# A change to a kernel

A Trainium2 kernel in raw Bass for eight cores. Each change is traced through the code before it is run; then its result is given, and at the end why.

## The inputs

From the reference program:

~~~python
kernel_name = 'mk_audio_tower_d1_tok_audfeat1024_r4_edd173'
~~~

The reference program's inputs, by name, type and shape, before any split over the cores:

~~~text
x: float32 [128, 250, 256]
L0_tok_w: float32 [256, 256]
L0_attn_time_maa_x: float32 [256]
L0_attn_time_maa_wkvrg: float32 [5, 256]
L0_attn_tm_w1: float32 [256, 160]
L0_attn_tm_w2: float32 [5, 32, 256]
L0_attn_time_decay: float32 [256]
L0_attn_td_w1: float32 [256, 64]
L0_attn_td_w2: float32 [64, 256]
L0_attn_time_faaaa: float32 [16, 16]
L0_attn_Wr: float32 [256, 256]
L0_attn_Wk: float32 [256, 256]
L0_attn_Wv: float32 [256, 256]
L0_attn_Wg: float32 [256, 256]
L0_attn_Wo: float32 [256, 256]
L0_attn_ln_w: float32 [256]
L0_attn_ln_b: float32 [256]
L0_ffn_combine_weights: float32 [2048, 8]
L0_ffn_top_idx: int32 [512, 8]
L0_ffn_W1: float32 [8, 256, 1024]
L0_ffn_b1: float32 [8, 1024]
L0_ffn_W2: float32 [8, 1024, 256]
L0_ffn_b2: float32 [8, 256]
~~~

## The kernel

This version passes the check below. Parts that the changes do not touch are left out, as marked.

~~~python
from contextlib import ExitStack
import concourse.bass as bass
from concourse import mybir
F32 = mybir.dt.float32
I32 = mybir.dt.int32
BF16 = mybir.dt.bfloat16
ALU = mybir.AluOpType
ACT = mybir.ActivationFunctionType
AX_X = mybir.AxisListType.X
P = 128
C = 256
NC = C // P
T = 125
B = 128
NCORES = 8
BL = B // NCORES
EPS = 1e-5
SIZES = (4, 4, 4, 4)
NG = len(SIZES)
assert sum(SIZES) == BL
STARTS = tuple(sum(SIZES[:g]) * T for g in range(NG))
GB = max(SIZES)
GT = GB * T
K = 16
HEADS = P // K
LORA = 32
NMIX = 5
DW = 64
UNITS = NC * K
BATCH = 4
BATCHES = UNITS // BATCH
QUAD = 32
VREP_RING, RING, RS_RING = 4, 4, 10
PADS, MADE = 3, 6
E, CAP, FF, NTOK = 8, 512, 1024, 2048
NF = FF // P
TPE = CAP // P
NQ = E * NF
HID_RING, H_BANKS = 4, 2
EARLY = 5
MOE = "moe"
MSEQ = -(-NTOK // T)
MFULL = MSEQ // NCORES
MT = MFULL * T + NTOK - (MSEQ - 1) * T
MTILES = -(-MT // P)
PLACES = 104
PASSES = -(-MT // PLACES)
assert PLACES <= P
assert MSEQ == NCORES * MFULL + 1 and MT <= STARTS[NG - 2]
COL = {"maa_x": 0, "maa": NC, "decay": NC * 6, "u": NC * 7, "ln_w": NC * 8, "ln_b": NC * 9}
NPAR = NC * 10
AHEAD_SLOT = {"tok0": 17, "tok1": 18, "mean": 21, "var": 25}
AHEAD_STEP = {"diff": 10, "gate": 20, "cent": 23, "xn": 28, "sx": 28, "xxx": 30}
SOONER = {1: 8}
FRONT_SLOT = {"m": 0, "m4": 1, "td": 6, "ww0": 8, "ww1": 8, "k0": 10, "k1": 11, "v0": 13, "v1": 14, "r0": 15, "r1": 16,
              "g0": 22, "g1": 23,
              **{f"delta{f}{c}": (3, 5, 7, 9, 12)[f] for f in range(NMIX) for c in range(NC)}}
RUK_SLOT = {"ruk0": 24, "ruk1": 26}
SCAN_SLOT = {"var0": 27}
TAIL_SLOT = {"var1": 9, "out0": 18, "out1": 20}
TAKE_0, TAKE_1 = 23, 7
YLAG = 5
FRONT_BANKS, TAIL_BANKS = 5, 1
NORM_WALK, FIRST_STEP_WALK, STEP_LAG = NG, NG + 1, -2
NORM_SLOT = {"mean": 2, "var": 7, "turn0": 14, "turn1": 15, "turn2": 16}
GATHER_AT, TAKE_STEP, SCATTER_AT, LISTS_STEP = 1, 2, 4, 1
MATCH_STEP = 5
LAYER_LAG = 2
STEPS, STEP_SLOTS = 1, 1
def walks():
    def at(g):
        return g if 0 <= g < NG else None
    return [(at(s + 1), at(s), at(s - 1), at(s - 2)) for s in range(-1, NG + 3)]
def steps_of(n, u):
    at = (n - FIRST_STEP_WALK) * UNITS + u - STEP_LAG
    return [q for q in range(at * STEPS // STEP_SLOTS, (at + 1) * STEPS // STEP_SLOTS) if 0 <= q < NQ]
def ahead_at(step, g):
    return (AHEAD_SLOT | AHEAD_STEP)[step] - SOONER.get(g, 0)
def pe_uses(kind):
    uses = []
# ... lines 81 to 101 left out
FRONT_TURN = {(use, g): n for n, (_, _, use, g) in enumerate(pe_uses("front"))}
TAIL_TURN = {(use, g): n for n, (_, _, use, g) in enumerate(pe_uses("tail"))}
def value_of(u):
    return u % BATCH * (K // BATCH) + u % K // BATCH
def lora_rows(f):
    first = f * LORA if f < NMIX - 1 else (f - 1) * LORA
    return slice(first, first + LORA)
def wait(eng, sem, value):
    if value > 0:
        eng.wait_ge(sem, value)
def tower(nc, d):
    with ExitStack() as ctx:
        def sb(name, shape, dt=F32):
            return ctx.enter_context(nc.sbuf_tensor(name, shape, dt))
        def ps(name):
            return ctx.enter_context(nc.psum_tensor(name, [P, 512], F32))
        def sem(name):
            return ctx.enter_context(nc.semaphore(name))
# ... lines 120 to 132 left out
        ahead_buf = sb("ahead_buf", [P, 6 * NC * GT])
        def ahead_part(first, chunks):
            return ahead_buf[:, first * GT:(first + chunks) * GT].rearrange("p (c n) -> p c n", n=GT)
        x_in = ahead_part(0, 2 * NC)
# ... lines 137 to 139 left out
        h2 = ahead_part(5 * NC, NC)
        h_res = sb("h_res", [P, 3, NC, GT])
        rstd = sb("rstd", [P, GT])
        xn = sb("xn", [P, NC, GB, T + 1])
        sx = sb("sx", [P, NC, GT])
        m_buf = sb("m_buf", [P, 3 * GT])
        m_a, m_b, td_h = (m_buf[:, n * GT:(n + 1) * GT] for n in range(3))
        x_f = sb("x_f", [P, NMIX, NC, GT])
        rk = m_buf[:, 0:NC * GT].rearrange("p (c n) -> p c n", n=GT)
        w_s = sb("w_s", [P, 2, NC, GB, T])
        k_s = sb("k_s", [P, 2, NC, GT])
        r_s = sb("r_s", [P, 2, NC, GB, T])
        v_f = sb("v_f", [P, 2, NC, GT])
        gate = sb("gate", [P, 2, NC, GT])
        y_now = sb("y_now", [P, 2, NC, GT])
        vrep = sb("vrep", [P, VREP_RING, GT])
        state = sb("state", [P, RING, GT + 1])
        rs = sb("rs", [P, RS_RING, GT])
        y = sb("y", [P, 2, NC, GT])
        y_sq = sb("y_sq", [P, NC, GT])
        params = sb("params", [P, NPAR])
        ident = sb("ident", [P, P])
        slots = sb("slots", [P, P])
        slot_col = sb("slot_col", [P, 1])
        b1 = sb("b1", [P, E, NF])
        b2 = sb("b2", [E, C])
        h_moe = sb("h_moe", [P, NC, MT])
        idx = sb("idx", [P, E * TPE], I32)
        idx_f = sb("idx_f", [P, E * TPE])
        row_of = sb("row_of", [P, E, E], BF16)
        pos8 = sb("pos8", [E, MT])
        scale8 = sb("scale8", [E, MT])
        pos_t = sb("pos_t", [P, MTILES, E])
        most8 = sb("most8", [E, 1])
        most = sb("most", [1, 1])
        overflow = sb("overflow", [1, 1], I32)
        x_rows = sb("x_rows", [P, MTILES, C])
        flat_f = x_f[:].rearrange("p f c n -> p (f c n)")
        same = flat_f[:, 0:E * TPE * MT // 2].bitcast(BF16).rearrange("p (t n) -> p t n", n=MT)
        flat_gate = gate[:].rearrange("p a c n -> p (a c n)")
        ids = flat_gate[:, 0:MT]
        own_w, present, places, ones8 = (flat_gate[0:E, (n + 1) * MT:(n + 2) * MT] for n in range(4))
        w2 = ahead_buf[:, 0:2 * NF * C].rearrange("p (s n c) -> p s n c", s=2, n=NF)
        moe_cent, moe_sq, moe_xn = (ahead_buf[:, 2 * NF * C + n * NC * MT:2 * NF * C + (n + 1) * NC * MT]
                                    .rearrange("p (c n) -> p c n", n=MT) for n in range(3))
        scale_wide, pos_wide = (t.rearrange("p s n -> p (s n)").rearrange("p (s n) -> p s n", s=2)
                                for t in (moe_cent, moe_sq))
        w1 = flat_f[:, 0:2 * NC * FF].rearrange("p (s c f) -> p s c f", s=2, c=NC)
        hid = flat_f[:, 2 * NC * FF:2 * NC * FF + HID_RING * PLACES].rearrange("p (s n) -> p s n", s=HID_RING)
        x_got = m_buf[:, 0:2 * NC * PLACES].rearrange("p (s n) -> p s n", s=2)
        o_rows = m_buf[:, 2 * C:4 * C].rearrange("p (s n) -> p s n", s=2)
        pick = sx[:].rearrange("p c n -> p (c n)")[:, 0:2 * MTILES * PLACES] \
            .rearrange("p (s j n) -> p s j n", s=2, j=MTILES)
        spread = xn[:].rearrange("p c b t -> p (c b t)")[:, 0:2 * MT].rearrange("p (s n) -> p s n", s=2)
        front_bank = [ps(f"front{n}") for n in range(FRONT_BANKS)]
        tail_bank = [ps(f"tail{n}") for n in range(TAIL_BANKS)]
        y_ps = ps("y_ps")
        kv = ps("kv")
        h_banks, o_bank, sum_banks = front_bank[0:H_BANKS], front_bank[2], front_bank[3:5]
        params_ready = sem("params_ready")
        lists_ready = sem("lists_ready")
        biases_ready = sem("biases_ready")
        picks_made = sem("picks_made")
        same_ready = sem("same_ready")
        counted = sem("counted")
        count_step = sem("count_step")
        pos_ready = sem("pos_ready")
        turned = sem("turned")
        turned_read = sem("turned_read")
        flag_ready = sem("flag_ready")
        moe_squared = sem("moe_squared")
# ... lines 211 to 215 left out
        h_filled = sem("h_filled")
        hid_ready = sem("hid_ready")
        hid_used = sem("hid_used")
        o_ready = sem("o_ready")
        lists_wide = [sem(f"lists_wide{n}") for n in range(2)]
        spread_made = sem("spread_made")
        outputs_padded = sem("outputs_padded")
        scattered = sem("scattered")
# ... lines 224 to 232 left out
        w_v_ready = sem("w_v_ready")
        front_filled = [sem(f"front_filled{n}") for n in range(FRONT_BANKS)]
        front_read = [sem(f"front_read{n}") for n in range(FRONT_BANKS)]
        tail_filled = [sem(f"tail_filled{n}") for n in range(TAIL_BANKS)]
        tail_read = [sem(f"tail_read{n}") for n in range(TAIL_BANKS)]
        x_loaded = sem("x_loaded")
        diff_ready = sem("diff_ready")
        gated = sem("gated")
        h_ready = sem("h_ready")
        res_ready = sem("res_ready")
        squared = sem("squared")
        rstd_ready = sem("rstd_ready")
        xn_ready = sem("xn_ready")
        sx_ready = sem("sx_ready")
        xxx_ready = sem("xxx_ready")
        xf_ready = sem("xf_ready")
        xw_ready = sem("xw_ready")
        decay_ready = sem("decay_ready")
        r_copied = sem("r_copied")
        vrep_loaded = [sem(f"vrep_loaded{n}") for n in range(VREP_RING)]
        kv_ready = sem("kv_ready")
        v_stored = [[sem(f"v_stored{n}{c}") for c in range(NC)] for n in range(2)]
        scanned = sem("scanned")
        rs_ready = sem("rs_ready")
        y_part = sem("y_part")
        y_read = sem("y_read")
        y_squared = sem("y_squared")
        yrstd_ready = sem("yrstd_ready")
        yn_ready = sem("yn_ready")
        affine_ready = sem("affine_ready")
        z_ready = sem("z_ready")
        stored = sem("stored")
        x_dram = d["x"].rearrange("a (c p) n -> p (a c) n", p=P)
        out_dram = d["out"].rearrange("(c p) n -> p c n", p=P)
        def place(use, g):
            if (use, g) in FRONT_TURN:
                turn, n = divmod(FRONT_TURN[use, g], FRONT_BANKS)
                return front_bank[n], turn, front_filled[n], front_read[n]
            turn, n = divmod(TAIL_TURN[use, g], TAIL_BANKS)
            return tail_bank[n], turn, tail_filled[n], tail_read[n]
        def bank_of(use, g):
            return place(use, g)[0]
        def read_sem(use, g):
            return place(use, g)[3]
        def free(eng, use, g):
            _, turn, _, read = place(use, g)
            wait(eng, read, turn)
        def filled(eng, use, g):
            _, turn, fill, _ = place(use, g)
            wait(eng, fill, turn + 1)
        def was_read(eng, use, g):
            _, turn, _, read = place(use, g)
            wait(eng, read, turn + 1)
        def cols(g):
            return MT if g == MOE else SIZES[g] * T
        def by_seq(ap):
            return ap.rearrange("p (b t) -> p b t", t=T)
        def moe_cols(g):
            return min(max(MT - STARTS[g], 0), cols(g))
        def stores(count):
            return sum(moe_cols(g) < cols(g) for g in range(max(count, 0)))
        w1_dram = d["W1"].rearrange("e (c p) f -> e p c f", p=P)
        w2_dram = d["W2"].rearrange("e (n p) c -> e p n c", p=P)
        def rows_of(j):
            return min(P, MT - j * P)
        def load_w1(eng, e):
            eng.dma_start(w1[:, e % 2], w1_dram[e % E]).then_inc(w_loaded[e % 2], 16)
        def load_w2(eng, e):
            eng.dma_start(w2[:, e % 2], w2_dram[e % E]).then_inc(w_loaded[e % 2], 16)
        def load_lists(eng, e):
            for wide, source in ((scale_wide, scale8), (pos_wide, pos8)):
                eng.dma_start(wide[:, e % 2, :],
                              source[e % E:e % E + 1, :].unsqueeze(1).to_broadcast([1, P, MT])) \
                    .then_inc(lists_wide[e % 2], 16)
        def if_overflow(engine):
            engine.wait_ge(flag_ready, 1)
            return engine.If(engine.value_load(overflow[0:1, 0:1], min_val=0, max_val=1) > 0)
        block = ctx.enter_context(nc.Block())
        def each_slot(eng_slot):
            for n, stages in enumerate(walks()):
                for u in range(UNITS):
                    eng_slot(n, u, *stages)
        def load_x(eng, g):
            eng.dma_start(x_in[:, :, 0:cols(g)], x_dram[:, :, STARTS[g]:STARTS[g] + cols(g)]).then_inc(x_loaded, 16)
        def load_square(eng, tile, name, done):
            eng.dma_start(tile[:], d[name].rearrange("(c p) n -> p c n", p=P)).then_inc(done, 16)
        SMALL = 1 + NMIX + 2 + 4
        def make_diff(engine, g):
            engine.tensor_tensor(diff[:, :, 0:cols(g)], x_in[:, 0:NC, 0:cols(g)], x_in[:, NC:2 * NC, 0:cols(g)],
                                 ALU.subtract).then_inc(diff_ready, 1)
        def make_sx(engine, g):
            for c in range(NC):
                last = engine.tensor_tensor(by_seq(sx[:, c, 0:cols(g)]), xn[:, c, 0:SIZES[g], 0:T],
                                            xn[:, c, 0:SIZES[g], 1:T + 1], ALU.subtract)
            last.then_inc(sx_ready, 1)
        @block.sync
        def _(sp):
# ... lines 330 to 342 left out
            sp.dma_start(slots[:], d["slots"]).then_inc(biases_ready, 16)
            sp.dma_start(slot_col[:], d["slot_col"]).then_inc(biases_ready, 16)
            sp.dma_start(b1[:], d["b1"].rearrange("p (e n) -> p e n", e=E)).then_inc(biases_ready, 16)
            sp.dma_start(b2[:], d["b2"]).then_inc(biases_ready, 16)
            def spread_values(u, g):
                c, v = u // K, value_of(u)
                if u % K == 0:
                    sp.wait_ge(v_stored[g % 2][c], 16 * (g // 2 + 1))
                wait(sp, kv_ready, g * UNITS + u - VREP_RING + 1)
                rows = d["v_rows"][g % 2, c, v * HEADS:(v + 1) * HEADS, 0:cols(g)]
                sp.dma_start(vrep[:, u % VREP_RING, 0:cols(g)], rows.unsqueeze(0).to_broadcast([K, HEADS, cols(g)])) \
                    .then_inc(vrep_loaded[u % VREP_RING], 16)
            def slot(n, u, ahead, front, scan, tail):
                if scan is not None:
                    spread_values(u, scan)
                if n == NORM_WALK and u == 8:
                    sp.wait_ge(xn_ready, NG)
                    sp.wait_ge(res_ready, NG)
                    filled(sp, "m4", NG - 1)
                    for e in range(2):
# ... lines 363 to 379 left out
            sp.wait_ge(moe_summed, NC)
            sp.dma_start(out_dram[:, :, 0:MT], h_moe[:]).then_inc(moe_stored, 16)
            sp.wait_ge(moe_stored, 16)
        @block.tensor
        def _(pe):
            pe.wait_ge(made, MADE)
            pe.wait_ge(tok_ready, 16)
            def dense(use, g, weights, moving):
                bank, _, fill, _ = place(use, g)
                free(pe, use, g)
                for i in range(NC):
                    last = nc.tensor.matmul(bank[:, 0:cols(g)], weights(i), moving(i)[:, 0:cols(g)],
                                            start=(i == 0), stop=(i == NC - 1))
                last.then_inc(fill, 1)
            def single(use, g, weights, moving):
                bank, _, fill, _ = place(use, g)
                free(pe, use, g)
                nc.tensor.matmul(bank[:, 0:cols(g)], weights, moving[:, 0:cols(g)], start=True, stop=True) \
                    .then_inc(fill, 1)
            def choose_rows():
                pe.wait_ge(picks_made, E + 1)
                for t in range(E * TPE):
                    if t % TPE == 0:
                        pe.wait_ge(same_ready, t // TPE + 1)
                    last = nc.tensor.matmul(y_ps[0:E, 0:MT], row_of[:, t // TPE, :], same[:, t, :],
                                            start=(t == 0), stop=(t == E * TPE - 1))
                last.then_inc(counted, 1)
            def turn_places():
                pe.wait_ge(pos_ready, 1)
                for j in range(MTILES):
                    rows = slice(j * P, j * P + rows_of(j))
                    nc.tensor.transpose(y_ps[0:rows_of(j), j * E:(j + 1) * E], pos8[:, rows], ident[0:E, 0:E])
                at = MTILES * E
                nc.tensor.transpose(y_ps[0:1, at:at + E], most8[:], ident[0:E, 0:E]).then_inc(turned, 1)
            def norm_use(use, g):
                bank, _, fill, _ = place(use, g)
# ... lines 416 to 424 left out
                else:
# ... lines 426 to 428 left out
                    for i in range(NC):
                        last = nc.tensor.transpose(bank[0:rows_of(j), i * P:(i + 1) * P],
                                                   moe_xn[:, i, j * P:j * P + rows_of(j)], ident[:])
                    last.then_inc(fill, 1)
            def gather(e):
                pe.wait_ge(pick_ready, e + 1)
                if e == 0:
                    for j in range(MTILES):
                        was_read(pe, f"turn{j}", MOE)
                bank, _, fill, _ = place(f"gather{e}", MOE)
                free(pe, f"gather{e}", MOE)
                for i in range(NC):
                    for j in range(MTILES):
                        last = nc.tensor.matmul(bank[:, i * PLACES:(i + 1) * PLACES], x_rows[:, j, i * P:(i + 1) * P],
                                                pick[:, e % 2, j, :], start=(j == 0), stop=(j == MTILES - 1))
                last.then_inc(fill, 1)
            def first_layer(q):
                e, n = divmod(q, NF)
                if n == 0:
                    pe.wait_ge(w_loaded[e % 2], 32 * (e // 2 + 1))
                    was_read(pe, f"gather{e}", MOE)
                wait(pe, hid_ready, q - H_BANKS + 1)
                for i in range(NC):
                    last = nc.tensor.matmul(h_banks[q % H_BANKS][:, 0:PLACES], w1[:, e % 2, i, n * P:(n + 1) * P],
                                            x_got[:, e % 2, i * PLACES:(i + 1) * PLACES],
                                            start=(i == 0), stop=(i == NC - 1))
                last.then_inc(h_filled, 1)
            def second_layer(q):
                e, n = divmod(q, NF)
                pe.wait_ge(hid_ready, q + 1)
                if n == 0:
                    wait(pe, o_ready, e)
                nc.tensor.matmul(o_bank[0:PLACES, 0:C], hid[:, q % HID_RING, :], w2[:, e % 2, n, :],
                                 start=(n == 0), stop=(n == NF - 1)).then_inc(hid_used, 1)
            def scatter(e):
                if e == 0:
                    pe.wait_ge(biases_ready, 16 * 4)
                    for c in range(NC):
                        nc.tensor.matmul(sum_banks[c][:, 0:MT], b2[:, c * P:(c + 1) * P], scale8[:], start=True,
                                         stop=False, skip_group_check=True)
                pe.wait_ge(o_ready, e + 1)
                pe.wait_ge(spread_made, e + 1)
                for c in range(NC):
                    last = nc.tensor.matmul(sum_banks[c][:, 0:MT], o_rows[:, e % 2, c * P:(c + 1) * P],
                                            spread[:, e % 2, :], start=False, stop=True, skip_group_check=True)
                last.then_inc(scattered, 1)
            def expert_step(q):
                e, n = divmod(q, NF)
                if q == 0:
                    gather(0)
                first_layer(q)
                if n == GATHER_AT and e + 1 < E:
                    gather(e + 1)
                if q >= LAYER_LAG:
                    second_layer(q - LAYER_LAG)
                if n == SCATTER_AT and e > 0:
                    scatter(e - 1)
                if q == NQ - 1:
                    for late in range(NQ - LAYER_LAG, NQ):
                        second_layer(late)
                    scatter(e)
            def front_use(use, g):
                chunk = int(use[-1]) if use[-1].isdigit() else 0
                out = slice(chunk * P, (chunk + 1) * P)
                if use in ("tok0", "tok1"):
                    wait(pe, diff_ready, g + 1)
                    dense(use, g, lambda i: w_tok[:, i, out], lambda i: diff[:, i, :])
                elif use == "mean":
                    wait(pe, h_ready, g + 1)
                    dense(use, g, lambda i: mean_w[:], lambda i: h2[:, i, :])
# ... lines 499 to 525 left out
            def tail_use(use, g):
                c = int(use[-1])
                if use in ("ruk0", "ruk1"):
                    was_read(pe, f"r{c}", g)
                    single(use, g, head_u[:, c, :], rk[:, c, :])
                elif use in ("var0", "var1"):
                    wait(pe, y_squared, g * NC + c + 1)
                    single(use, g, head_mean[:], y_sq[:, c, :])
                else:
                    wait(pe, z_ready, g * NC + NC)
                    dense(use, g, lambda i: w_o[:, i, c * P:(c + 1) * P], lambda i: y[:, g % 2, i, :])
            def sum_keys(b, g):
                c, j = divmod(b, K // BATCH)
                wait(pe, rs_ready, g * UNITS + (b + 1) * BATCH)
                if j == 0:
                    wait(pe, y_read, g * NC + c)
                for q in range(BATCH):
                    u = b * BATCH + q
                    last = nc.tensor.matmul(y_ps[q * QUAD:(q + 1) * QUAD, 0:cols(g)], value_sum[:, j, :],
                                            rs[:, (g * UNITS + u) % RS_RING, 0:cols(g)], start=(j == 0),
                                            stop=(j == K // BATCH - 1))
                last.then_inc(y_part, 1)
# ... lines 548 to 579 left out
        def _(dve):
# ... lines 581 to 588 left out
            nc.vector.memset(state[:, :, 0:1], 0.0).then_inc(made, 1)
            nc.vector.memset(xn[:, :, :, 0:1], 0.0).then_inc(made, 1)
            def set_up():
                dve.wait_ge(small_ready, 16 * SMALL)
# ... lines 593 to 604 left out
                last.then_inc(w_v_ready, 1)
            def compare_lists(first, last_expert):
                if first == 0:
                    dve.wait_ge(lists_ready, 16 * 4)
                    nc.vector.tensor_copy(idx_f[:], idx[:]).then_inc(count_step, 1)
                    dve.wait_ge(count_step, 1)
                for t in range(first * TPE, last_expert * TPE):
                    last = nc.vector.tensor_scalar(same[:, t, :], ids, idx_f[:, t:t + 1], None, ALU.is_equal)
                    if t % TPE == TPE - 1:
                        last.then_inc(same_ready, 1)
            def place_rows():
                dve.wait_ge(counted, 1)
                count = y_ps[0:E, 0:MT]
                nc.vector.memset(ones8, 1.0).then_inc(count_step, 1)
                nc.vector.tensor_tensor(scale8[:], count, own_w, ALU.mult).then_inc(count_step, 1)
                nc.vector.tensor_scalar(present, count, 1.0, None, ALU.min).then_inc(count_step, 1)
                dve.wait_ge(count_step, 4)
                nc.vector.tensor_tensor_scan(places, ones8, present, 0.0, ALU.mult, ALU.add).then_inc(count_step, 1)
                dve.wait_ge(count_step, 5)
                nc.vector.tensor_tensor(places, places, present, ALU.mult).then_inc(count_step, 1)
                dve.wait_ge(count_step, 6)
                nc.vector.tensor_reduce(most8[:], places, AX_X, ALU.max)
                nc.vector.tensor_scalar(pos8[:], places, -1.0, None, ALU.add).then_inc(pos_ready, 1)
            def take_places():
                nc.vector.memset(pos_t[:], -1.0).then_inc(turned_read, 1)
                dve.wait_ge(turned, 1)
                dve.wait_ge(turned_read, 1)
                for j in range(MTILES):
                    rows = rows_of(j)
                    nc.vector.tensor_copy(pos_t[0:rows, j, :], y_ps[0:rows, j * E:(j + 1) * E])
                at = MTILES * E
                nc.vector.tensor_reduce(most[:], y_ps[0:1, at:at + E], AX_X, ALU.max).then_inc(turned_read, 1)
                dve.wait_ge(turned_read, 2)
                nc.vector.tensor_scalar(overflow[:], most[:], float(PLACES), None, ALU.is_gt).then_inc(flag_ready, 1)
            def make_pick(e):
                if e >= 2:
                    filled(dve, f"gather{e - 2}", MOE)
                for j in range(MTILES):
                    last = nc.vector.tensor_scalar(pick[:, e % 2, j, :], slots[:, 0:PLACES],
                                                   pos_t[:, j, e % E:e % E + 1], None,
                                                   ALU.is_equal)
                last.then_inc(pick_ready, 1)
            def make_spread(e):
                dve.wait_ge(lists_wide[e % 2], 32 * (e // 2 + 1))
                wait(dve, scattered, e - 1)
                nc.vector.scalar_tensor_tensor(spread[:, e % 2, :], pos_wide[:, e % 2, :], slot_col[:],
                                               scale_wide[:, e % 2, :], ALU.is_equal, ALU.mult) \
                    .then_inc(spread_made, 1)
            def expert_step(q):
                e, n = divmod(q, NF)
                if n == MATCH_STEP:
                    make_spread(e)
                    if e + 2 < E:
                        make_pick(e + 2)
            def multiply(u, g):
                c = u // K
                if u == 0:
                    was_read(dve, "k0", g)
                    was_read(dve, "k1", g)
                count = g * UNITS + u
                wait(dve, vrep_loaded[u % VREP_RING], 16 * (count // VREP_RING + 1))
                wait(dve, scanned, count)
                nc.vector.tensor_tensor(kv[:, 0:cols(g)], vrep[:, u % VREP_RING, 0:cols(g)],
                                        k_s[:, g % 2, c, 0:cols(g)], ALU.mult).then_inc(kv_ready, 1)
            def scan_unit(u, g):
                if u == 0:
                    wait(dve, decay_ready, g * NC + NC)
                wait(dve, kv_ready, g * UNITS + u + 1)
                wait(dve, rs_ready, g * UNITS + u + 1 - RING)
                w = w_s[:, g % 2, u // K, 0:SIZES[g]].rearrange("p b t -> p (b t)")
                nc.vector.tensor_tensor_scan(state[:, u % RING, 1:cols(g) + 1], w,
                                             kv[:, 0:cols(g)],
                                             0.0, ALU.mult, ALU.add).then_inc(scanned, 1)
            def take_y(c, g):
                wait(dve, y_part, g * BATCHES + (c + 1) * (K // BATCH))
                if g > 1:
                    filled(dve, "out1", g - 2)
                nc.vector.tensor_tensor(y[:, g % 2, c, 0:cols(g)], y_ps[:, 0:cols(g)], y_now[:, g % 2, c, 0:cols(g)],
                                        ALU.add).then_inc(y_read, 1)
            def normalise(c, g):
                wait(dve, yrstd_ready, g * NC + c + 1)
                nc.vector.tensor_tensor(y[:, g % 2, c, 0:cols(g)], y[:, g % 2, c, 0:cols(g)], y_sq[:, c, 0:cols(g)],
                                        ALU.mult).then_inc(yn_ready, 1)
            def slot(n, u, ahead, front, scan, tail):
                if u == 0 and front == 0:
# ... lines 690 to 700 left out
                if n == NORM_WALK and u == NORM_SLOT["mean"] + 2:
                    filled(dve, "mean", MOE)
                    filled(dve, "m4", NG - 1)
                    mean = bank_of("mean", MOE)[:, 0:MT].unsqueeze(1).to_broadcast([P, NC, MT])
                    nc.vector.tensor_tensor(moe_cent, h_moe[:], mean, ALU.subtract).then_inc(read_sem("mean", MOE), 1)
                if n == NORM_WALK and u == 12:
                    dve.wait_ge(moe_rstd_ready, 1)
                    for i in range(NC):
                        last = nc.vector.tensor_tensor(moe_xn[:, i, :], moe_cent[:, i, :], rstd[:, 0:MT], ALU.mult)
                    last.then_inc(moe_xn_ready, 1)
                if n == NORM_WALK and u == FRONT_SLOT["delta40"] + 12:
                    dve.wait_ge(biases_ready, 16 * 4)
                    for e in range(2):
                        make_pick(e)
                if n == FIRST_STEP_WALK and u == 0:
                    filled(dve, "ruk1", NG - 1)
                    nc.vector.memset(o_rows[P - QUAD:, :, :], 0.0).then_inc(outputs_padded, 1)
                for q in steps_of(n, u):
                    expert_step(q)
                if scan is not None:
                    multiply(u, scan)
                    scan_unit(u, scan)
                if scan is not None:
                    if u == TAKE_0:
                        take_y(0, scan)
                    if u == SCAN_SLOT["var0"] + 3:
                        normalise(0, scan)
                if tail is not None:
                    g = tail
# ... lines 730 to 733 left out
                    for c in range(NC):
                        if u == (3, TAIL_SLOT["var1"] + 6)[c]:
                            wait(dve, affine_ready, g * NC + c + 1)
                            was_read(dve, f"g{c}", g)
                            nc.vector.tensor_tensor(y[:, g % 2, c, 0:cols(g)], y[:, g % 2, c, 0:cols(g)],
                                                    gate[:, g % 2, c, 0:cols(g)], ALU.mult).then_inc(z_ready, 1)
                    for c in range(NC):
                        use = f"out{c}"
# ... lines 742 to 754 left out
                if front is not None:
# ... lines 756 to 775 left out
                    for c in range(NC):
# ... lines 777 to 783 left out
                        if u == RUK_SLOT[f"ruk{c}"] + 1:
# ... lines 785 to 787 left out
                            nc.vector.tensor_tensor(y_now[:, g % 2, c, 0:cols(g)], bank_of(use, g)[:, 0:cols(g)],
                                                    v_f[:, g % 2, c, 0:cols(g)], ALU.mult).then_inc(read_sem(use, g), 1)
                if ahead is not None:
                    g = ahead
                    if u == ahead_at("gate", g):
                        was_read(dve, "tok0", g)
                        was_read(dve, "tok1", g)
                        nc.vector.scalar_tensor_tensor(th[:, :, 0:cols(g)], th[:, :, 0:cols(g)], 1.0,
                                                       diff[:, :, 0:cols(g)], ALU.add, ALU.mult).then_inc(gated, 1)
                        wait(dve, gated, g + 1)
                        wait(dve, res_ready, g)
                        nc.vector.scalar_tensor_tensor(h2[:, :, 0:cols(g)], x_in[:, NC:2 * NC, 0:cols(g)], 2.0,
                                                       th[:, :, 0:cols(g)], ALU.mult, ALU.add).then_inc(h_ready, 1)
                    if u == ahead_at("cent", g):
                        filled(dve, "mean", g)
# ... lines 803 to 825 left out
            with if_overflow(nc.vector):
                for e in range(E, PASSES * E):
# ... lines 828 to 835 left out
                    make_spread(e)
                dve.wait_ge(scattered, PASSES * E)
            dve.wait_ge(scattered, E)
            for c in range(NC):
                nc.vector.tensor_tensor(h_moe[:, c, :], h_moe[:, c, :], sum_banks[c][:, 0:MT], ALU.add) \
                    .then_inc(moe_summed, 1)
        @block.gpsimd
        def _(pool):
# ... lines 844 to 849 left out
            def read_state(u, g):
                wait(pool, scanned, g * UNITS + u + 1)
                if u == 0:
                    wait(pool, r_copied, g * NC + NC)
                wait(pool, y_part, (g * UNITS + u - RS_RING) // BATCH + 1)
                r = r_s[:, g % 2, u // K, 0:SIZES[g]].rearrange("p b t -> p (b t)")
                nc.gpsimd.tensor_tensor(rs[:, (g * UNITS + u) % RS_RING, 0:cols(g)], r,
                                        state[:, u % RING, 0:cols(g)], ALU.mult) \
                    .then_inc(rs_ready, 1)
# ... lines 859 to 885 left out
        def _(act):
            def tanh_tables():
                nc.scalar.preload_act_table_set("silu_and_others")
# ... lines 889 to 893 left out
            act.dma_start(head_to_value[:], d["head_to_value"]).then_inc(small_ready, 16)
            act.dma_start(value_sum[:], d["value_sum"].rearrange("p (j m) -> p j m", m=QUAD)).then_inc(small_ready, 16)
            load_square(act, w_g, "Wg", big_ready)
            load_square(act, w_o, "Wo", big_ready)
            def exp_tables():
                nc.scalar.preload_act_table_set("natural_log_exp_and_others")
            act.wait_ge(made, MADE)
            def column(name, c):
                return params[:, COL[name] + c:COL[name] + c + 1]
            def inverse_root(out, use, g, eps, done, tables=False):
                if tables:
                    exp_tables()
                filled(act, use, g)
                nc.scalar.activation(out, bank_of(use, g)[:, 0:cols(g)], ACT.Ln, bias=eps[:]).then_inc(read_sem(use, g), 1)
                was_read(act, use, g)
                nc.scalar.activation(out, out, ACT.Exp, scale=-0.5).then_inc(done, 1)
            def square(c, g):
                wait(act, y_read, g * NC + c + 1)
                wait(act, yn_ready, (g - 1) * NC + c + 1)
                nc.scalar.activation(y_sq[:, c, 0:cols(g)], y[:, g % 2, c, 0:cols(g)], ACT.Square).then_inc(y_squared, 1)
            def take_rows(e):
                use = f"gather{e}"
                filled(act, use, MOE)
                if e >= 2:
                    act.wait_ge(h_filled, (e - 1) * NF)
                nc.scalar.copy(x_got[:, e % 2, :], bank_of(use, MOE)[:, 0:NC * PLACES]).then_inc(read_sem(use, MOE), 1)
            def take_outputs(e):
                act.wait_ge(hid_used, (e + 1) * NF)
                act.wait_ge(outputs_padded, 1)
                wait(act, scattered, e - 1)
                nc.scalar.copy(o_rows[0:PLACES, e % 2, :], o_bank[0:PLACES, 0:C]).then_inc(o_ready, 1)
            def gelu(q):
                e, n = divmod(q, NF)
                act.wait_ge(h_filled, q + 1)
                wait(act, hid_used, q - HID_RING + 1)
                nc.scalar.activation(hid[:, q % HID_RING, :], h_banks[q % H_BANKS][:, 0:PLACES], ACT.Gelu_apprx_tanh,
                                     bias=b1[:, e % E, n:n + 1]).then_inc(hid_ready, 1)
            def expert_step(q):
                e, n = divmod(q, NF)
                if q == 0:
                    act.wait_ge(biases_ready, 16 * 4)
                    take_rows(0)
                if n == TAKE_STEP and e > 0:
                    take_outputs(e - 1)
                gelu(q)
                if n == GATHER_AT + 1 and e + 1 < E:
                    take_rows(e + 1)
                if n == 0 and 0 < e < E - 1:
                    load_w1(act, e + 1)
                if n == TAKE_STEP and 0 < e < E - 1:
                    load_w2(act, e + 1)
                if q == NQ - 1:
                    take_outputs(e)
            def slot(n, u, ahead, front, scan, tail):
# ... lines 948 to 950 left out
                if n == NORM_WALK and u == 10:
                    inverse_root(rstd[:, 0:MT], "var", MOE, eps1, moe_rstd_ready)
                if n == NORM_WALK:
                    for j in range(MTILES):
                        use = f"turn{j}"
                        if u == NORM_SLOT[use] + 2:
                            act.wait_ge(rows_zeroed, 1)
                            filled(act, use, MOE)
                            nc.scalar.copy(x_rows[0:rows_of(j), j, :], bank_of(use, MOE)[0:rows_of(j), 0:C]) \
                                .then_inc(read_sem(use, MOE), 1)
                if n < FIRST_STEP_WALK:
                    exp_at = FRONT_SLOT["g1"] + 2 - SOONER.get(ahead, 0)
                    tanh_at = exp_at + 2 if ahead in SOONER else UNITS - 1
                    if (front is not None and u == FRONT_SLOT["td"] + 2) or u == exp_at:
                        exp_tables()
                    if (front is not None and u == FRONT_SLOT["ww0"] + 3) or u == tanh_at:
                        tanh_tables()
                if scan is not None:
                    g = scan
                    if u == TAKE_0:
                        square(0, g)
                    if u == SCAN_SLOT["var0"] + (n < FIRST_STEP_WALK):
                        inverse_root(y_sq[:, 0, 0:cols(g)], "var0", g, eps1, yrstd_ready,
                                     n >= FIRST_STEP_WALK)
                if tail is not None:
                    g = tail
                    if u == TAKE_1:
                        square(1, g)
                    if u == TAIL_SLOT["var1"] + (n < FIRST_STEP_WALK):
                        inverse_root(y_sq[:, 1, 0:cols(g)], "var1", g, eps1, yrstd_ready,
                                     n >= FIRST_STEP_WALK)
                    for c in range(NC):
# ... lines 983 to 986 left out
                    if u == TAIL_SLOT["out1"] + 3 and moe_cols(g) < cols(g):
                        was_read(act, "out0", g)
                        was_read(act, "out1", g)
                        first = moe_cols(g)
                        act.dma_start(out_dram[:, :, STARTS[g] + first:STARTS[g] + cols(g)],
                                      h_res[:, g % 3, :, first:cols(g)]).then_inc(stored, 16)
                for q in steps_of(n, u):
                    expert_step(q)
                if front is not None:
# ... lines 996 to 1001 left out
                    if u == FRONT_SLOT["ww0"] + 1:
                        wait(act, scanned, (g - 1) * UNITS)
                        for c in range(NC):
                            use = f"ww{c}"
# ... lines 1006 to 1009 left out
                        for c in range(NC):
                            was_read(act, f"ww{c}", g)
                            nc.scalar.activation(w_s[:, g % 2, c, 0:SIZES[g], 1:T], w_s[:, g % 2, c, 0:SIZES[g], 1:T],
                                                 ACT.Exp, scale=-1.0).then_inc(decay_ready, 1)
                    for c in range(NC):
                        use = f"k{c}"
                        if u == FRONT_SLOT[use] + 1:
                            wait(act, kv_ready, (g - 1) * UNITS)
                            filled(act, use, g)
                            nc.scalar.copy(k_s[:, g % 2, c, 0:cols(g)], bank_of(use, g)[:, 0:cols(g)]) \
                                .then_inc(read_sem(use, g), 1)
                        use = f"v{c}"
                        if u == FRONT_SLOT[use] + 1:
                            filled(act, use, g)
                            nc.scalar.copy(v_f[:, g % 2, c, 0:cols(g)], bank_of(use, g)[:, 0:cols(g)]) \
                                .then_inc(read_sem(use, g), 1)
                            wait(act, kv_ready, (g - 1) * UNITS)
                            was_read(act, use, g)
                            act.dma_start(d["v_rows"][g % 2, c, :, 0:cols(g)], v_f[:, g % 2, c, 0:cols(g)]) \
                                .then_inc(v_stored[g % 2][c], 16)
                        use = f"r{c}"
                        if u == FRONT_SLOT[use] + 1:
                            wait(act, rs_ready, (g - 1) * UNITS)
                            filled(act, use, g)
                            nc.scalar.copy(r_s[:, g % 2, c, 0:SIZES[g], 1:T],
# ... lines 1035 to 1063 left out
            with if_overflow(nc.scalar):
                for e in range(E, PASSES * E):
# ... lines 1066 to 1073 left out
                    take_outputs(e)
            act.wait_ge(stored, 16 * stores(NG))
def core_sequences():
    rest = list(range(MSEQ, B))
    cores = []
    for j in range(NCORES):
        own = list(range(j * MFULL, (j + 1) * MFULL)) + ([MSEQ - 1] if j == 0 else [])
        cores.append(own + [rest.pop(0) for _ in range(BL - len(own))])
    return cores
def kernel(**inputs):
# ... lines 1084 to 1086 left out
    def get(name):
        return np.asarray(inputs[name])
    def columns(a):
        return a.reshape(-1, P).T
# ... lines 1091 to 1133 left out
    d = {name[3:]: nc.dram_tensor(name, a.shape, mybir.dt.from_np(a.dtype), kind="ExternalInput").ap()
         for name, a in in_maps[0].items()}
    d["v_rows"] = nc.dram_tensor("v_rows", (2, NC, P, GT), F32, kind="Internal").ap()
    d["out"] = nc.dram_tensor("out", (C, BL * T), F32, kind="ExternalOutput").ap()
# ... lines 1138 to 1144 left out
~~~

## The check

Each version is built for the chip and then run in the instruction-level simulator with its race detector on. The run must end, and the outputs must be finite and agree with the reference within bounds. A version can fail by a data race, a semaphore race, a deadlock, NaN or inf, wrong values, a read of memory that it has not written, or a refusal by the build. The simulator fills memory that was never written with NaN and refuses most reads of bytes that still belong to an earlier tile.

## Change 1, to the kernel above

~~~diff
--- before.py
+++ after.py
@@ -36,7 +36,7 @@
 NF = FF // P
 TPE = CAP // P
 NQ = E * NF
-HID_RING, H_BANKS = 4, 2
+HID_RING, H_BANKS = 4, 3
 EARLY = 5
 MOE = "moe"
 MSEQ = -(-NTOK // T)
@@ -60,10 +60,11 @@
 TAIL_SLOT = {"var1": 9, "out0": 18, "out1": 20}
 TAKE_0, TAKE_1 = 23, 7
 YLAG = 5
-FRONT_BANKS, TAIL_BANKS = 5, 1
+FRONT_BANKS, TAIL_BANKS = 4, 1
 NORM_WALK, FIRST_STEP_WALK, STEP_LAG = NG, NG + 1, -2
 NORM_SLOT = {"mean": 2, "var": 7, "turn0": 14, "turn1": 15, "turn2": 16}
 GATHER_AT, TAKE_STEP, SCATTER_AT, LISTS_STEP = 1, 2, 4, 1
+FIRST_SCATTER = E // 2
 MATCH_STEP = 5
 LAYER_LAG = 2
 STEPS, STEP_SLOTS = 1, 1
@@ -153,6 +154,7 @@
         gate = sb("gate", [P, 2, NC, GT])
         y_now = sb("y_now", [P, 2, NC, GT])
         vrep = sb("vrep", [P, VREP_RING, GT])
+        kv = sb("kv", [P, GT])
         state = sb("state", [P, RING, GT + 1])
         rs = sb("rs", [P, RS_RING, GT])
         y = sb("y", [P, 2, NC, GT])
@@ -186,16 +188,23 @@
                                 for t in (moe_cent, moe_sq))
         w1 = flat_f[:, 0:2 * NC * FF].rearrange("p (s c f) -> p s c f", s=2, c=NC)
         hid = flat_f[:, 2 * NC * FF:2 * NC * FF + HID_RING * PLACES].rearrange("p (s n) -> p s n", s=HID_RING)
+        free_w, free_k, free_v = (t[:, 0].rearrange("p c n -> p (c n)")
+                                  for t in (w_s[:].rearrange("p a c b t -> p a c (b t)"), k_s, v_f))
+        o_rows = [part[:, n * C:(n + 1) * C] for part, first, last in ((m_buf, 2, 5), (free_w, 0, 3), (free_v, 0, 2))
+                  for n in range(first, last)]
         x_got = m_buf[:, 0:2 * NC * PLACES].rearrange("p (s n) -> p s n", s=2)
-        o_rows = m_buf[:, 2 * C:4 * C].rearrange("p (s n) -> p s n", s=2)
         pick = sx[:].rearrange("p c n -> p (c n)")[:, 0:2 * MTILES * PLACES] \
             .rearrange("p (s j n) -> p s j n", s=2, j=MTILES)
-        spread = xn[:].rearrange("p c b t -> p (c b t)")[:, 0:2 * MT].rearrange("p (s n) -> p s n", s=2)
+        flat_xn, flat_sx = xn[:].rearrange("p c b t -> p (c b t)"), sx[:].rearrange("p c n -> p (c n)")
+        spread = [part[:, at:at + MT] for part, at in ([(flat_xn, n * MT) for n in range(3)]
+                                                       + [(free_k, n * MT) for n in range(3)]
+                                                       + [(free_v, 2 * C), (flat_sx, 2 * MTILES * PLACES)])]
         front_bank = [ps(f"front{n}") for n in range(FRONT_BANKS)]
         tail_bank = [ps(f"tail{n}") for n in range(TAIL_BANKS)]
         y_ps = ps("y_ps")
-        kv = ps("kv")
-        h_banks, o_bank, sum_banks = front_bank[0:H_BANKS], front_bank[2], front_bank[3:5]
+        w_ps = ps("w_ps")
+        k_ps = ps("k_ps")
+        h_banks, o_bank, sum_banks = front_bank[0:H_BANKS], front_bank[3], (w_ps, k_ps)
         params_ready = sem("params_ready")
         lists_ready = sem("lists_ready")
         biases_ready = sem("biases_ready")
@@ -251,6 +260,8 @@
         r_copied = sem("r_copied")
         vrep_loaded = [sem(f"vrep_loaded{n}") for n in range(VREP_RING)]
         kv_ready = sem("kv_ready")
+        k_placed = sem("k_placed")
+        w_placed = sem("w_placed")
         v_stored = [[sem(f"v_stored{n}{c}") for c in range(NC)] for n in range(2)]
         scanned = sem("scanned")
         rs_ready = sem("rs_ready")
@@ -463,14 +474,15 @@
             def scatter(e):
                 if e == 0:
                     pe.wait_ge(biases_ready, 16 * 4)
+                    pe.wait_ge(scanned, NG * UNITS)
                     for c in range(NC):
                         nc.tensor.matmul(sum_banks[c][:, 0:MT], b2[:, c * P:(c + 1) * P], scale8[:], start=True,
                                          stop=False, skip_group_check=True)
                 pe.wait_ge(o_ready, e + 1)
                 pe.wait_ge(spread_made, e + 1)
                 for c in range(NC):
-                    last = nc.tensor.matmul(sum_banks[c][:, 0:MT], o_rows[:, e % 2, c * P:(c + 1) * P],
-                                            spread[:, e % 2, :], start=False, stop=True, skip_group_check=True)
+                    last = nc.tensor.matmul(sum_banks[c][:, 0:MT], o_rows[e % E][:, c * P:(c + 1) * P],
+                                            spread[e % E], start=False, stop=True, skip_group_check=True)
                 last.then_inc(scattered, 1)
             def expert_step(q):
                 e, n = divmod(q, NF)
@@ -481,8 +493,10 @@
                     gather(e + 1)
                 if q >= LAYER_LAG:
                     second_layer(q - LAYER_LAG)
-                if n == SCATTER_AT and e > 0:
+                if n == SCATTER_AT and e > FIRST_SCATTER:
                     scatter(e - 1)
+                if n % 2 == 0 and e == FIRST_SCATTER:
+                    scatter(n // 2)
                 if q == NQ - 1:
                     for late in range(NQ - LAYER_LAG, NQ):
                         second_layer(late)
@@ -646,8 +660,8 @@
                 last.then_inc(pick_ready, 1)
             def make_spread(e):
                 dve.wait_ge(lists_wide[e % 2], 32 * (e // 2 + 1))
-                wait(dve, scattered, e - 1)
-                nc.vector.scalar_tensor_tensor(spread[:, e % 2, :], pos_wide[:, e % 2, :], slot_col[:],
+                wait(dve, scattered, e - E + 1)
+                nc.vector.scalar_tensor_tensor(spread[e % E], pos_wide[:, e % 2, :], slot_col[:],
                                                scale_wide[:, e % 2, :], ALU.is_equal, ALU.mult) \
                     .then_inc(spread_made, 1)
             def expert_step(q):
@@ -664,14 +678,23 @@
                 count = g * UNITS + u
                 wait(dve, vrep_loaded[u % VREP_RING], 16 * (count // VREP_RING + 1))
                 wait(dve, scanned, count)
-                nc.vector.tensor_tensor(kv[:, 0:cols(g)], vrep[:, u % VREP_RING, 0:cols(g)],
-                                        k_s[:, g % 2, c, 0:cols(g)], ALU.mult).then_inc(kv_ready, 1)
+                if u % K == 0:
+                    keys = k_s[:, g % 2, c, 0:cols(g)]
+                else:
+                    wait(dve, k_placed, g * NC + c + 1)
+                    keys = k_ps[:, 0:cols(g)]
+                nc.vector.tensor_tensor(kv[:, 0:cols(g)], vrep[:, u % VREP_RING, 0:cols(g)], keys, ALU.mult) \
+                    .then_inc(kv_ready, 1)
             def scan_unit(u, g):
                 if u == 0:
                     wait(dve, decay_ready, g * NC + NC)
                 wait(dve, kv_ready, g * UNITS + u + 1)
                 wait(dve, rs_ready, g * UNITS + u + 1 - RING)
-                w = w_s[:, g % 2, u // K, 0:SIZES[g]].rearrange("p b t -> p (b t)")
+                if u % K == 0:
+                    w = w_s[:, g % 2, u // K, 0:SIZES[g]].rearrange("p b t -> p (b t)")
+                else:
+                    wait(dve, w_placed, g * NC + u // K + 1)
+                    w = w_ps[:, 0:cols(g)]
                 nc.vector.tensor_tensor_scan(state[:, u % RING, 1:cols(g) + 1], w,
                                              kv[:, 0:cols(g)],
                                              0.0, ALU.mult, ALU.add).then_inc(scanned, 1)
@@ -714,7 +737,8 @@
                         make_pick(e)
                 if n == FIRST_STEP_WALK and u == 0:
                     filled(dve, "ruk1", NG - 1)
-                    nc.vector.memset(o_rows[P - QUAD:, :, :], 0.0).then_inc(outputs_padded, 1)
+                    for rows in o_rows:
+                        nc.vector.memset(rows[P - QUAD:, :], 0.0).then_inc(outputs_padded, 1)
                 for q in steps_of(n, u):
                     expert_step(q)
                 if scan is not None:
@@ -907,6 +931,15 @@
                 nc.scalar.activation(out, bank_of(use, g)[:, 0:cols(g)], ACT.Ln, bias=eps[:]).then_inc(read_sem(use, g), 1)
                 was_read(act, use, g)
                 nc.scalar.activation(out, out, ACT.Exp, scale=-0.5).then_inc(done, 1)
+            def place_keys(c, g):
+                was_read(act, f"k{c}", g)
+                wait(act, kv_ready, g * UNITS + c * K)
+                nc.scalar.copy(k_ps[:, 0:cols(g)], k_s[:, g % 2, c, 0:cols(g)]).then_inc(k_placed, 1)
+            def place_decays(c, g):
+                wait(act, decay_ready, g * NC + c + 1)
+                wait(act, scanned, g * UNITS + c * K)
+                nc.scalar.copy(w_ps[:, 0:cols(g)], w_s[:, g % 2, c, 0:SIZES[g]].rearrange("p b t -> p (b t)")) \
+                    .then_inc(w_placed, 1)
             def square(c, g):
                 wait(act, y_read, g * NC + c + 1)
                 wait(act, yn_ready, (g - 1) * NC + c + 1)
@@ -919,9 +952,9 @@
                 nc.scalar.copy(x_got[:, e % 2, :], bank_of(use, MOE)[:, 0:NC * PLACES]).then_inc(read_sem(use, MOE), 1)
             def take_outputs(e):
                 act.wait_ge(hid_used, (e + 1) * NF)
-                act.wait_ge(outputs_padded, 1)
-                wait(act, scattered, e - 1)
-                nc.scalar.copy(o_rows[0:PLACES, e % 2, :], o_bank[0:PLACES, 0:C]).then_inc(o_ready, 1)
+                act.wait_ge(outputs_padded, E)
+                wait(act, scattered, e - E + 1)
+                nc.scalar.copy(o_rows[e % E][0:PLACES, :], o_bank[0:PLACES, 0:C]).then_inc(o_ready, 1)
             def gelu(q):
                 e, n = divmod(q, NF)
                 act.wait_ge(h_filled, q + 1)
@@ -967,6 +1000,9 @@
                         tanh_tables()
                 if scan is not None:
                     g = scan
+                    if u % K == 0:
+                        place_keys(u // K, g)
+                        place_decays(u // K, g)
                     if u == TAKE_0:
                         square(0, g)
                     if u == SCAN_SLOT["var0"] + (n < FIRST_STEP_WALK):
~~~

### Trace

1. Hunks in order.
 - `H_BANKS` 2→3, `FRONT_BANKS` 5→4, new `FIRST_SCATTER` = 4.
 - `kv` moves to SBUF, [P, 500].
 - `o_rows` and `spread` become lists of eight slices over `m_buf`, `w_s`, `k_s`, `v_f`, `xn` and `sx`.
 - New banks `w_ps` and `k_ps`; `o_bank` becomes front 3; the sum banks are `w_ps`, `k_ps`.
 - New semaphores `k_placed`, `w_placed`.
 - `scatter` waits for `scanned` and indexes by `e % E`; scatters are rescheduled.
 - `make_spread` and `take_outputs` wait for `e - E + 1`.
 - `multiply` and `scan_unit` read PSUM except where `u % K == 0`.
 - Eight padding memsets; `take_outputs` waits for 8.
 - ACT gains `place_keys` and `place_decays` at u = 0 and 16.

2. Space. PSUM: 4 front + 1 tail + `y_ps` + `w_ps` + `k_ps` = 8 banks. `kv` adds 2000 bytes. The printed tensors come to about 181 KB (decimal) with `kv`; the weights are left out, so the total cannot be formed. Roughly 32 KB remains under about 208 KiB. Semaphores: two added, one `front_filled` and one `front_read` removed, so the count is level.

3. Bounds. MT = 250 + 2048 - 2000 = 298, MTILES = 3, GT = 500.
 - `m_buf` rows 2..4: columns 512 to 1280 of 1500; `x_got` ends at 416.
 - `free_w`: 768 of 1000. `free_k`: 894 of 1000.
 - `free_v`: rows 0 to 512, spread 512 to 810, of 1000.
 - `flat_xn`: 894 of 1008. `flat_sx`: 624 to 922 of 1000, behind `pick`, which ends at 624.
 Nothing overlaps.

4. Operands. DVE `tensor_tensor` takes `vrep` (SBUF) with `k_ps` (PSUM); the scan takes `w_ps` (PSUM) with `kv` (SBUF). The Trainium skill's PSUM page allows at most one PSUM tensor input per VectorE instruction, and each has one. All start at partition 0. ACT writes PSUM as fp32.

5. Can ACT overwrite `k_ps` or `w_ps` under a reader? `place_keys(1, g)` waits `kv_ready` ≥ 32g+16, so units 0..15 have read. `place_decays(1, g)` waits `scanned` ≥ 32g+16. During unit 16 DVE reads `k_s` and `w_s` in SBUF; unit 17 waits `k_placed` ≥ 2g+2 and `w_placed` ≥ 2g+2. For c = 0, ACT waits 32g, all earlier groups, and unit 1 waits 2g+1. No bank is shared at one time.

6. Do those ACT waits close a cycle? At slot 16 ACT needs DVE through unit 15. That scan needs `rs_ready` through unit 11, whose pool wait is (32g+11-10)//4+1 = 8g+1, the first batch of g. That batch's inputs are units 0..3, and with `YLAG` 5 it is expected near slot 8; the PE placement is left out. Expert steps follow q = 32(n-5)+u+2, so at (5,15) PE is at q = 17 and needs `hid_ready` 16, made by ACT at slot 13. At slot 0, ACT needs only the previous walk's DVE slot 31. No cycle in the printed lines.

7. Do four front banks starve PE? A use waits for the reader of the use four before. `k0` at 10 follows `ww0`, read by ACT at 9. `v0` at 13 follows `k0`, read at 11. If the norm uses are front ones, `delta31` at 9 may wait for MOE `var`, read by ACT at 10; that read needs only PE slot 7. `turn2` at 16 may wait for `turn0`, read at the head of ACT slot 16, before `place_keys`. With `SOONER`, `delta40` may wait for `tok0`, needed at DVE slot 12 before the delta read. `pe_uses` is left out, so these orders are reconstructed; none closes.

8. Expert banks. `first_layer(q)` waits `hid_ready` ≥ q-2, the gelu of q-3, which last used bank q%3: q = 3 waits for 1, q = 63 waits for 61. First touches of front 0..3 come after `was_read(gather0)`, produced by ACT at (4,30), past its reads of `g0` and `g1`. PE's own `was_read` of r before `ruk` covers the r-bank reads. `second_layer` keeps the `o_ready` wait for front 3.

9. Are the aliased buffers dead when memset at (5,0)? Group 3 uses index 1; index 0 last served group 2.
 - `w_s[:,0]`: ACT's copy is closed by DVE's `w_placed` ≥ 6 at unit 17; DVE's own reads by its later waits on `scanned`.
 - `k_s[:,0]`: likewise by `k_placed` ≥ 6; its first spread write is q = 29.
 - `v_f[:,0]`: its DMA to `v_rows` was awaited by SP (`v_stored` ≥ 32) before the vrep DMAs on which DVE waited, which orders both chunks.
 - `m_buf` 1024..1280 was `td_h`: its ww matmuls precede `ruk1` on PE, and matmuls complete in program order, so `filled(dve, "ruk1", NG - 1)` covers them.

10. Padding and reuse. Eight memsets each increment `outputs_padded`; ACT waits for E = 8 before any copy into rows 0..103, so rows 104..127 are zero. In the first pass each slot is used once, so dropping the `scattered` waits is sound. For e = 8 the wait is `scattered` ≥ 1, the reader of slot 0.

11. Scatter schedule. e = 4 gives q = 32, 34, 36, 38 → scatter 0, 1, 2, 3; q = 44, 52, 60 → 4, 5, 6; the end → 7. All eight occur once. `scatter(3)` at q = 38 needs `o_ready` 4, made by ACT at q = 34 from `hid_used` 32, reached at PE q = 33. `scatter(4)` needs `spread_made` 5, made at DVE q = 37.

12. PE blocks at q = 32, slot (5,30), for `scanned` 128. DVE's last scan is slot 31 and needs `rs_ready` 124; rs 123 needs `y_part` (123-10)//4+1 = 29, group 3's fifth batch, expected about slot 24, after `take_y(0)` at 23. `normalise(0)` at slot 30 needs ACT's slot 27. DVE at q = 29 needs `gather3`, issued at q = 17. Nothing there needs PE past slot 30. The wait also proves every `k_ps` and `w_ps` read complete before the sum matmuls start.

13. Sum banks: the b2 matmul with `start=True` clears each bank's `has_written` bits and overwrites its columns 0:MT, then scatters accumulate; nothing else writes there afterwards. The final DVE add waits `scattered` ≥ E.

14. Remaining doubt: a left-out line (`set_up`, SP list loads) could use `kv` as PSUM, front bank 4, or a `scattered` wait. No printed line uses `kv` as PSUM or front bank 4. The riskiest new access is the sum matmul into `w_ps` and `k_ps`, closed by `pe.wait_ge(scanned, NG * UNITS)`; next is the padding write into `v_f`, closed through `v_stored` and `vrep_loaded`. The forecast is a pass.

Verdict before the run: it passes the check (chance of passing: 80 in 100).

### Result

The version passed the check.

## Why change 1 passed

A near version failed with a data race:

~~~text
PsumBankConflict: PSUM bank conflict (core 0): Activation READ(front0) and the earlier PE WRITE(front0) both use PSUM bank 0, partitions 0-31, and nothing orders them: the earlier instruction is PE instruction #333 and engine Activation is only synchronized with PE instructions through #331.
Prior Instruction I-1015 :  PE Matmult out=[dt.float32@front0_set+104:[[512, 128], [1, 104]]] in=[dt.float32@m_buf_set+104:[[1500, 128], [1, 104]], dt.float32@x_f_set+1152:[[5000, 128], [1, 128]]] start_tensor_calc=False stop_tensor_calc=True tile_size=(128, 128) tile_position=(0, 0)  update:S[h_filled]++1
[cut]
~~~

From that version to this one (the hunks that bear on the fault; 7 others are left out):

~~~diff
--- before.py
+++ after.py
@@ -37,5 +37,5 @@
 TPE = CAP // P
 NQ = E * NF
-HID_RING, H_RING = 4, 4
+HID_RING, H_BANKS = 4, 3
 EARLY = 5
 MOE = "moe"
@@ -198,7 +205,5 @@
         w_ps = ps("w_ps")
         k_ps = ps("k_ps")
-        h_bank, o_bank, sum_banks = front_bank[0], front_bank[1], front_bank[2:4]
-        def h_part(q):
-            return h_bank[:, q % H_RING * PLACES:(q % H_RING + 1) * PLACES]
+        h_banks, o_bank, sum_banks = front_bank[0:H_BANKS], front_bank[3], (w_ps, k_ps)
         params_ready = sem("params_ready")
         lists_ready = sem("lists_ready")
@@ -454,7 +459,7 @@
                     pe.wait_ge(w_loaded[e % 2], 32 * (e // 2 + 1))
                     was_read(pe, f"gather{e}", MOE)
-                wait(pe, hid_ready, q - H_RING + 1)
+                wait(pe, hid_ready, q - H_BANKS + 1)
                 for i in range(NC):
-                    last = nc.tensor.matmul(h_part(q), w1[:, e % 2, i, n * P:(n + 1) * P],
+                    last = nc.tensor.matmul(h_banks[q % H_BANKS][:, 0:PLACES], w1[:, e % 2, i, n * P:(n + 1) * P],
                                             x_got[:, e % 2, i * PLACES:(i + 1) * PLACES],
                                             start=(i == 0), stop=(i == NC - 1))
@@ -944,12 +953,12 @@
             def take_outputs(e):
                 act.wait_ge(hid_used, (e + 1) * NF)
-                act.wait_ge(outputs_padded, 1)
-                wait(act, scattered, e - 1)
-                nc.scalar.copy(o_rows[0:PLACES, e % 2, :], o_bank[0:PLACES, 0:C]).then_inc(o_ready, 1)
+                act.wait_ge(outputs_padded, E)
+                wait(act, scattered, e - E + 1)
+                nc.scalar.copy(o_rows[e % E][0:PLACES, :], o_bank[0:PLACES, 0:C]).then_inc(o_ready, 1)
             def gelu(q):
                 e, n = divmod(q, NF)
                 act.wait_ge(h_filled, q + 1)
                 wait(act, hid_used, q - HID_RING + 1)
-                nc.scalar.activation(hid[:, q % HID_RING, :], h_part(q), ACT.Gelu_apprx_tanh,
+                nc.scalar.activation(hid[:, q % HID_RING, :], h_banks[q % H_BANKS][:, 0:PLACES], ACT.Gelu_apprx_tanh,
                                      bias=b1[:, e % E, n:n + 1]).then_inc(hid_ready, 1)
             def expert_step(q):
~~~

The easiest place to break is the expert bank reuse. While the activation engine runs `gelu(q)`, PE already writes step q+1. In this version `h_banks[q % H_BANKS]` with `H_BANKS` = 3 puts steps q, q+1 and q+2 in different banks. `wait(pe, hid_ready, q - H_BANKS + 1)` then holds PE until gelu q-3, the last reader of the bank about to be written, has finished.

The near version kept four slices of one bank: `h_bank` was `front_bank[0]`, `h_part(q)` gave each step 104 columns, and PE waited only for `q - H_RING + 1`. Addresses were disjoint, but the bank was shared. The message's PE write, at `front0_set+104` with weights at `x_f_set+1152` (1024 + 128), is step 1, second chunk. Activation is ordered only through #331, likely the last matmul of step 0, so its read is likely `gelu(0)`, while #333 wrote the same bank unordered.

The PSUM page gives the rule: accesses by two engines are guarded by bank × quadrant, not by address. It reports an error status and mostly wrong data for such pairs on trn2. The near version was not run on a chip.

The sum banks are a separate risk, held by `pe.wait_ge(scanned, NG * UNITS)`: every scan that reads `w_ps` and every product that reads `k_ps` is then complete.

The trace in hindsight. The forecast was right. Step 8 decided it: banks by q % 3, "q = 3 waits for 1, q = 63 waits for 61". Steps 12 and 13 cover the sum banks. Steps 6, 7 and 12 rest partly on left-out lines: the place of `sum_keys` in a slot and the order from `pe_uses`. Step 8 never says which bank `gather` takes, also left out. The pass settles, for the simulator, that those orders close no cycle and that the weights fit beside about 181 KB. The overflow arm's left-out lines stay open, as nothing shows that it ran.

To carry over. When a PSUM ring between TensorE and another engine is reshaped, check that slots which can be in use together lie in different banks, and that the producer's wait count matches the number of banks, because disjoint columns of one bank do not separate two engines.
